# Extra matmuls on the tensor engine while the two attention pipelines fill (layer 0 and layer 1)

A Trainium2 kernel in raw Bass, reviewed for correctness before it was run.

## The reference

~~~python
import numpy as np
import jax
import jax.numpy as jnp
def _softmax(x, axis=-1):
    return jax.nn.softmax(x, axis=axis)
def _gelu(x):
    return jax.nn.gelu(x, approximate=True)
def _silu(x):
    return jax.nn.silu(x)
def _sigmoid(x):
    return jax.nn.sigmoid(x)
def _layernorm(x, axis=-1, eps=1e-05):
    m = jnp.mean(x, axis=axis, keepdims=True)
    v = jnp.var(x, axis=axis, keepdims=True)
    return (x - m) / jnp.sqrt(v + eps)
def _scatter_add(tgt, idx, src, axis=0):
    return tgt.at[idx].add(src)
def _segment_sum(src, seg, n):
    return jax.ops.segment_sum(src, seg, n)
kernel_name = 'mk_seq_preln_d2_jaxref_r8_228978'
def setup_inputs(seed: int=0):
    np.random.seed(seed)
    _w = jnp.asarray
    def _L0_attn_setup():
        import jax, jax.numpy as jnp
        import numpy as np
        RMS_EPS = 1e-05
        def _l2norm(t):
            return t / jnp.linalg.norm(t, axis=-1, keepdims=True)
        def _delta_rule(q, k, v, beta):
            B, H, N, Dk = q.shape
            Dv = v.shape[-1]
            qT = jnp.moveaxis(q, 2, 0)
            kT = jnp.moveaxis(k, 2, 0)
            vT = jnp.moveaxis(v, 2, 0)
            bT = jnp.moveaxis(beta, 2, 0)
            def step(S, inp):
                q_t, k_t, v_t, b_t = inp
                pred = jnp.einsum('bhk,bhkv->bhv', k_t, S)
                err = (v_t - pred) * b_t[..., None]
                S = S + jnp.einsum('bhk,bhv->bhkv', k_t, err)
                o_t = jnp.einsum('bhk,bhkv->bhv', q_t, S)
                return (S, o_t)
            S0 = jnp.zeros((B, H, Dk, Dv), q.dtype)
            _, oT = jax.lax.scan(step, S0, (qT, kT, vT, bT))
            return jnp.moveaxis(oT, 0, 2)
        key = jax.random.key(seed)
        ks = jax.random.split(key, 7)
        B, N, D, H = (8, 128, 128, 4)
        Dv = D // H
        s = lambda k, shp, fan: jax.random.normal(k, shp, jnp.float32) * (1.0 / np.sqrt(fan))
        return {'x': jax.random.normal(ks[0], (B, N, D), jnp.float32), 'Wq': s(ks[1], (D, D), D), 'Wk': s(ks[2], (D, D), D), 'Wv': s(ks[3], (D, D), D), 'Wbeta': s(ks[4], (D, H), D), 'Wo': s(ks[5], (D, D), D), 'g_norm': jnp.ones((Dv,), jnp.float32)}
    _L0_attn_in = _L0_attn_setup()
    def _L0_ffn_setup():
        import jax, jax.numpy as jnp
        import numpy as np
        B, S, H, NH, E, F = (4, 128, 128, 16, 8, 512)
        D = H // NH
        EPS = 1e-05
        def _layernorm(x, g, b):
            mu = jnp.mean(x, axis=-1, keepdims=True)
            var = jnp.var(x, axis=-1, keepdims=True)
            return (x - mu) * jax.lax.rsqrt(var + EPS) * g + b
        key = jax.random.key(seed)
        ks = jax.random.split(key, 16)
        s = 0.02
        return {'x': jax.random.normal(ks[0], (B, S, H), jnp.float32), 'ln1_g': jnp.ones((H,), jnp.float32), 'ln1_b': jnp.zeros((H,), jnp.float32), 'ln2_g': jnp.ones((H,), jnp.float32), 'ln2_b': jnp.zeros((H,), jnp.float32), 'wq': jax.random.normal(ks[1], (H, H), jnp.float32) * s, 'bq': jnp.zeros((H,), jnp.float32), 'wk': jax.random.normal(ks[2], (H, H), jnp.float32) * s, 'bk': jnp.zeros((H,), jnp.float32), 'wv': jax.random.normal(ks[3], (H, H), jnp.float32) * s, 'bv': jnp.zeros((H,), jnp.float32), 'wo': jax.random.normal(ks[4], (H, H), jnp.float32) * s, 'bo': jnp.zeros((H,), jnp.float32), 'gate_w': jax.random.normal(ks[5], (H, E), jnp.float32) * s, 'gate_b': jnp.zeros((E,), jnp.float32), 'w1': jax.random.normal(ks[6], (E, H, F), jnp.float32) * s, 'b1': jnp.zeros((E, F), jnp.float32), 'w2': jax.random.normal(ks[7], (E, F, H), jnp.float32) * s, 'b2': jnp.zeros((E, H), jnp.float32)}
    _L0_ffn_in = _L0_ffn_setup()
    def _L1_attn_setup():
        import jax, jax.numpy as jnp
        import numpy as np
        HEADS = 32
        DIM_HEAD = 32
        EPS = 1e-06
        key = jax.random.key(seed)
        k1, k2, k3 = jax.random.split(key, 3)
        b, n, dim = (2, 256, 128)
        x = jax.random.normal(k1, (b, n, dim), dtype=jnp.float32)
        w_qkv = jax.random.normal(k2, (dim, 3 * HEADS * DIM_HEAD), dtype=jnp.float32) * dim ** (-0.5)
        w_out = jax.random.normal(k3, (HEADS * DIM_HEAD, dim), dtype=jnp.float32) * dim ** (-0.5)
        b_out = jnp.zeros((dim,), dtype=jnp.float32)
        ln_gamma = jnp.ones((dim,), dtype=jnp.float32)
        ln_beta = jnp.zeros((dim,), dtype=jnp.float32)
        return {'x': x, 'w_qkv': w_qkv, 'w_out': w_out, 'b_out': b_out, 'ln_gamma': ln_gamma, 'ln_beta': ln_beta}
    _L1_attn_in = _L1_attn_setup()
    def _L1_ffn_setup():
        import jax, jax.numpy as jnp
        import numpy as np
        B, N, D = (4, 256, 128)
        SPARSITY = 0.01
        key = jax.random.key(seed)
        k1, k2, k3 = jax.random.split(key, 3)
        x = jax.random.normal(k1, (B, N, D), dtype=jnp.float32)
        spatial = jax.random.normal(k2, (D, D), dtype=jnp.float32) * 0.02
        freq = jnp.fft.fft(spatial, axis=-1)
        k = int(D * SPARSITY)
        mag = jnp.abs(freq)
        kth = jax.lax.top_k(mag, k)[0][:, -1:]
        w_sparse = jnp.where(mag >= kth, freq, 0.0 + 0j)
        bias = jax.random.normal(k3, (D,), dtype=jnp.float32) * 0.01
        return {'x': x, 'w_freq_real': jnp.real(w_sparse).astype(jnp.float32), 'w_freq_imag': jnp.imag(w_sparse).astype(jnp.float32), 'bias': bias}
    _L1_ffn_in = _L1_ffn_setup()
    _d = {'L0_attn_x': _L0_attn_in['x'], 'L0_attn_Wq': _L0_attn_in['Wq'], 'L0_attn_Wk': _L0_attn_in['Wk'], 'L0_attn_Wv': _L0_attn_in['Wv'], 'L0_attn_Wbeta': _L0_attn_in['Wbeta'], 'L0_attn_Wo': _L0_attn_in['Wo'], 'L0_attn_g_norm': _L0_attn_in['g_norm'], 'L0_ffn_ln1_g': _L0_ffn_in['ln1_g'], 'L0_ffn_ln1_b': _L0_ffn_in['ln1_b'], 'L0_ffn_ln2_g': _L0_ffn_in['ln2_g'], 'L0_ffn_ln2_b': _L0_ffn_in['ln2_b'], 'L0_ffn_wq': _L0_ffn_in['wq'], 'L0_ffn_bq': _L0_ffn_in['bq'], 'L0_ffn_wk': _L0_ffn_in['wk'], 'L0_ffn_bk': _L0_ffn_in['bk'], 'L0_ffn_wv': _L0_ffn_in['wv'], 'L0_ffn_bv': _L0_ffn_in['bv'], 'L0_ffn_wo': _L0_ffn_in['wo'], 'L0_ffn_bo': _L0_ffn_in['bo'], 'L0_ffn_gate_w': _L0_ffn_in['gate_w'], 'L0_ffn_gate_b': _L0_ffn_in['gate_b'], 'L0_ffn_w1': _L0_ffn_in['w1'], 'L0_ffn_b1': _L0_ffn_in['b1'], 'L0_ffn_w2': _L0_ffn_in['w2'], 'L0_ffn_b2': _L0_ffn_in['b2'], 'L1_attn_w_qkv': _L1_attn_in['w_qkv'], 'L1_attn_w_out': _L1_attn_in['w_out'], 'L1_attn_b_out': _L1_attn_in['b_out'], 'L1_attn_ln_gamma': _L1_attn_in['ln_gamma'], 'L1_attn_ln_beta': _L1_attn_in['ln_beta'], 'L1_ffn_w_freq_real': _L1_ffn_in['w_freq_real'], 'L1_ffn_w_freq_imag': _L1_ffn_in['w_freq_imag'], 'L1_ffn_bias': _L1_ffn_in['bias']}
    _x0 = _d['L0_attn_x']
    _d['L0_attn_x'] = jax.random.normal(jax.random.fold_in(jax.random.key(seed), 1), (8, 512, 128), dtype=_x0.dtype)
    del _x0
    return _d
def reference(L0_attn_x, L0_attn_Wq, L0_attn_Wk, L0_attn_Wv, L0_attn_Wbeta, L0_attn_Wo, L0_attn_g_norm, L0_ffn_ln1_g, L0_ffn_ln1_b, L0_ffn_ln2_g, L0_ffn_ln2_b, L0_ffn_wq, L0_ffn_bq, L0_ffn_wk, L0_ffn_bk, L0_ffn_wv, L0_ffn_bv, L0_ffn_wo, L0_ffn_bo, L0_ffn_gate_w, L0_ffn_gate_b, L0_ffn_w1, L0_ffn_b1, L0_ffn_w2, L0_ffn_b2, L1_attn_w_qkv, L1_attn_w_out, L1_attn_b_out, L1_attn_ln_gamma, L1_attn_ln_beta, L1_ffn_w_freq_real, L1_ffn_w_freq_imag, L1_ffn_bias):
    def _L0_attn_ref(x, Wq, Wk, Wv, Wbeta, Wo, g_norm):
        import jax, jax.numpy as jnp
        import numpy as np
        RMS_EPS = 1e-05
        def _l2norm(t):
            return t / jnp.linalg.norm(t, axis=-1, keepdims=True)
        def _delta_rule(q, k, v, beta):
            B, H, N, Dk = q.shape
            Dv = v.shape[-1]
            qT = jnp.moveaxis(q, 2, 0)
            kT = jnp.moveaxis(k, 2, 0)
            vT = jnp.moveaxis(v, 2, 0)
            bT = jnp.moveaxis(beta, 2, 0)
            def step(S, inp):
                q_t, k_t, v_t, b_t = inp
                pred = jnp.einsum('bhk,bhkv->bhv', k_t, S)
                err = (v_t - pred) * b_t[..., None]
                S = S + jnp.einsum('bhk,bhv->bhkv', k_t, err)
                o_t = jnp.einsum('bhk,bhkv->bhv', q_t, S)
                return (S, o_t)
            S0 = jnp.zeros((B, H, Dk, Dv), q.dtype)
            _, oT = jax.lax.scan(step, S0, (qT, kT, vT, bT))
            return jnp.moveaxis(oT, 0, 2)
        B, N, D = x.shape
        H = Wbeta.shape[1]
        Dk = Wq.shape[1] // H
        Dv = Wv.shape[1] // H
        split = lambda t, d: t.reshape(B, N, H, d).transpose(0, 2, 1, 3)
        q = _l2norm(split(x @ Wq, Dk))
        k = _l2norm(split(x @ Wk, Dk))
        v = split(x @ Wv, Dv)
        beta = jax.nn.sigmoid(x @ Wbeta).transpose(0, 2, 1)
        o = _delta_rule(q, k, v, beta)
        o = o * jax.lax.rsqrt(jnp.mean(o * o, axis=-1, keepdims=True) + RMS_EPS) * g_norm
        o = o.transpose(0, 2, 1, 3).reshape(B, N, H * Dv)
        return o @ Wo
    def _L0_ffn_ref(x, ln1_g, ln1_b, ln2_g, ln2_b, wq, bq, wk, bk, wv, bv, wo, bo, gate_w, gate_b, w1, b1, w2, b2):
        import jax, jax.numpy as jnp
        import numpy as np
        B, S, H, NH, E, F = (4, 128, 128, 16, 8, 512)
        D = H // NH
        EPS = 1e-05
        def _layernorm(x, g, b):
            mu = jnp.mean(x, axis=-1, keepdims=True)
            var = jnp.var(x, axis=-1, keepdims=True)
            return (x - mu) * jax.lax.rsqrt(var + EPS) * g + b
        b, s, h = x.shape
        hn = _layernorm(x, ln1_g, ln1_b)
        q = (hn @ wq + bq).reshape(b, s, NH, D).transpose(0, 2, 1, 3)
        k = (hn @ wk + bk).reshape(b, s, NH, D).transpose(0, 2, 1, 3)
        v = (hn @ wv + bv).reshape(b, s, NH, D).transpose(0, 2, 1, 3)
        scores = jnp.einsum('bhqd,bhkd->bhqk', q, k) / jnp.sqrt(jnp.float32(D))
        attn = jax.nn.softmax(scores, axis=-1)
        o = jnp.einsum('bhqk,bhkd->bhqd', attn, v)
        o = o.transpose(0, 2, 1, 3).reshape(b, s, h)
        x = x + (o @ wo + bo)
        hn2 = _layernorm(x, ln2_g, ln2_b).reshape(-1, h)
        logits = hn2 @ gate_w + gate_b
        idx = jnp.argmax(logits, axis=-1)
        mid = jax.nn.relu(jnp.einsum('th,ehf->etf', hn2, w1) + b1[:, None, :])
        y = jnp.einsum('etf,efh->eth', mid, w2) + b2[:, None, :]
        moe = y[idx, jnp.arange(hn2.shape[0])]
        return x + moe.reshape(b, s, h)
    def _L1_attn_ref(x, w_qkv, w_out, b_out, ln_gamma, ln_beta):
        import jax, jax.numpy as jnp
        import numpy as np
        HEADS = 32
        DIM_HEAD = 32
        EPS = 1e-06
        b, n, dim = x.shape
        scale = DIM_HEAD ** (-0.5)
        qkv = x @ w_qkv
        qkv = qkv.reshape(b, n, 3, HEADS, DIM_HEAD)
        qkv = jnp.transpose(qkv, (2, 0, 3, 1, 4))
        q, k, v = (qkv[0], qkv[1], qkv[2])
        dots = jnp.einsum('bhnd,bhmd->bhnm', q, k) * scale
        attn = jax.nn.softmax(dots, axis=-1)
        out = jnp.einsum('bhnm,bhmd->bhnd', attn, v)
        out = jnp.transpose(out, (0, 2, 1, 3)).reshape(b, n, HEADS * DIM_HEAD)
        out = out @ w_out + b_out
        mu = jnp.mean(out, axis=-1, keepdims=True)
        var = jnp.mean((out - mu) ** 2, axis=-1, keepdims=True)
        out = (out - mu) / jnp.sqrt(var + EPS) * ln_gamma + ln_beta
        return out
    def _L1_ffn_ref(x, w_freq_real, w_freq_imag, bias):
        import jax, jax.numpy as jnp
        import numpy as np
        B, N, D = (4, 256, 128)
        SPARSITY = 0.01
        w = jax.lax.complex(w_freq_real, w_freq_imag)
        x_freq = jnp.fft.fft(x, axis=-1)
        y_freq = jnp.einsum('bnd,do->bno', x_freq, w)
        y = jnp.real(jnp.fft.ifft(y_freq, axis=-1))
        return y + bias
    x = L0_attn_x
    x = x + _L0_attn_ref(_layernorm(x, axis=-1), L0_attn_Wq, L0_attn_Wk, L0_attn_Wv, L0_attn_Wbeta, L0_attn_Wo, L0_attn_g_norm)
    x = x + _L0_ffn_ref(_layernorm(x, axis=-1), L0_ffn_ln1_g, L0_ffn_ln1_b, L0_ffn_ln2_g, L0_ffn_ln2_b, L0_ffn_wq, L0_ffn_bq, L0_ffn_wk, L0_ffn_bk, L0_ffn_wv, L0_ffn_bv, L0_ffn_wo, L0_ffn_bo, L0_ffn_gate_w, L0_ffn_gate_b, L0_ffn_w1, L0_ffn_b1, L0_ffn_w2, L0_ffn_b2)
    x = x + _L1_attn_ref(_layernorm(x, axis=-1), L1_attn_w_qkv, L1_attn_w_out, L1_attn_b_out, L1_attn_ln_gamma, L1_attn_ln_beta)
    x = x + _L1_ffn_ref(_layernorm(x, axis=-1), L1_ffn_w_freq_real, L1_ffn_w_freq_imag, L1_ffn_bias)
    return x
_drawn_inputs = setup_inputs
def setup_inputs(seed=0):
    import zlib
    import numpy as np
    out = dict(_drawn_inputs(seed))
    spreads = {'L0_attn_g_norm': (1.0, 0.2),
     'L0_ffn_ln1_g': (1.0, 0.6),
     'L0_ffn_ln1_b': (0.0, 0.8),
     'L0_ffn_ln2_g': (1.0, 0.56),
     'L0_ffn_ln2_b': (0.0, 0.482),
     'L0_ffn_bq': (0.0, 0.8),
     'L0_ffn_bk': (0.0, 0.8),
     'L0_ffn_bv': (0.0, 0.294),
     'L0_ffn_bo': (0.0, 0.1),
     'L0_ffn_gate_b': (0.0, 0.1),
     'L0_ffn_b1': (0.0, 0.458),
     'L0_ffn_b2': (0.0, 0.1),
     'L1_attn_b_out': (0.0, 0.1),
     'L1_attn_ln_gamma': (1.0, 0.2),
     'L1_attn_ln_beta': (0.0, 0.1)}
    factors = {'L0_ffn_wq': 8.0, 'L0_ffn_wk': 8.0, 'L0_ffn_wv': 6.508, 'L1_ffn_bias': 8.0}
    for name, (base, spread) in spreads.items():
        noise = np.random.default_rng([zlib.crc32(name.encode()), seed]).standard_normal(out[name].shape)
        drawn = base * np.exp(spread * noise) if base else spread * noise
        out[name] = jnp.asarray(drawn.astype(out[name].dtype))
    for name, factor in factors.items():
        out[name] = (out[name] * factor).astype(out[name].dtype)
    return out
~~~

## The kernel before

This version passed the check below.

Parts that the change does not touch are left out, as marked.

~~~python
from contextlib import ExitStack
import numpy as np
import concourse.bass as bass
from concourse import mybir
F32 = mybir.dt.float32
F16 = mybir.dt.float16
ALU = mybir.AluOpType
ACT = mybir.ActivationFunctionType
AX = mybir.AxisListType.X
P = 128
B, N, D = 8, 512, 128
NT = N // P
T = B * NT
def phase_semaphores(nc, ctx, tag):
    held = []
    def clear():
        nc.clear_and_free_semaphores(held)
        nc.all_engine_barrier()
    def new(name):
        held.append(nc.alloc_semaphore(name=name + tag))
        return held[-1]
    ctx.callback(clear)
# ... lines 23 to 49 left out
HA, DA = 4, 32
CH = N // DA
LB = DA // 2
LN_EPS = 1e-5
RMS_EPS = 1e-5
NORM_GROUPS = ((0, 1), (1, 4), (4, B))
def over_chunks(mask):
    return mask[:, :].unsqueeze(1).broadcast_to([P, CH, DA])
def delta_front(nc, g, ins, scratch):
    with ExitStack() as ctx:
        sb = lambda name, shape: ctx.enter_context(nc.sbuf_tensor(name, shape, F32))
        sem = phase_semaphores(nc, ctx, "_a")
        pb = lambda name, *shape: ctx.enter_context(nc.psum_tensor(name + "_ps_a", [P, *shape], F32))
# ... lines 63 to 87 left out
        N_BUILT = 5 + 2 * HA
# ... lines 89 to 164 left out
        def _(dve):
# ... lines 166 to 232 left out
            def invert(half, rows):
                batches = slice(half * B // 2, (half + 1) * B // 2)
                for i in rows:
# ... lines 236 to 239 left out
                    settle()
                    row = dve.tensor_reduce(inv[:, batches, 0:i, i], terms[:, :, 0:i, 0:i], AX, ALU.add, negate=True)
                    if i == LB - 1:
                        row.then_inc(inv_ready[half], 1)
# ... lines 244 to 337 left out
        def _(pe):
# ... lines 339 to 345 left out
            def project(b):
# ... lines 347 to 350 left out
                for n, (bank, lhsT) in enumerate(zip((q_bank, k_bank, beta_bank, v_bank), weights)):
                    if b >= 1:
                        pe.wait_ge(sems[n], taken[n])
                    pe.matmul(bank[:, :], lhsT, xnT[:, b % 2, :], start=True, stop=True).then_inc(proj_ps.sem, 1)
            def grams(b):
                pe.wait_ge(kqT_ready.sem, kqT_ready.made(b, 0))
                if b >= 1:
                    pe.wait_ge(gram_sb.sem, gram_sb.made(b - 1, 0))
                for c in range(CH):
                    for h in range(HA):
                        rows = slice(h * DA, (h + 1) * DA)
                        last = pe.matmul(gram_bank[rows, c // (CH // 2), c % (CH // 2) * 2 * DA:(c % (CH // 2) + 1) * 2 * DA],
                                         g.kqT[rows, b, c, 0, :], g.kqT[rows, b, c, :, :], start=True, stop=True)
                last.then_inc(gram_ps.sem, 1)
            pe.wait_ge(built, N_BUILT)
# ... lines 366 to 384 left out
def delta_solve(nc, g, scratch):
    with ExitStack() as ctx:
        sb = lambda name, shape: ctx.enter_context(nc.sbuf_tensor(name, shape, F32))
        sem = phase_semaphores(nc, ctx, "_s")
        pb = lambda name: ctx.enter_context(nc.psum_tensor(name + "_ps_s", [P, 4, N], F32))
# ... lines 390 to 397 left out
        HC = CH // 2
        UNITS = [(e, i) for e in range(2) for i in range(2)]
# ... lines 400 to 405 left out
        def _(pe):
            def chunks(bank, e, i, lhsT, rhs, ready):
                for c in range(i * HC, (i + 1) * HC):
                    for h in range(HA):
                        rows = slice(h * DA, (h + 1) * DA)
                        last = pe.matmul(half(bank, e, i)[rows, c - i * HC, :], lhsT[rows, e, c, :], rhs(rows, c), start=True, stop=True)
                last.then_inc(ready.sem, 1)
            def solve(pair):
# ... lines 414 to 430 left out
        def _(pool):
# ... lines 432 to 438 left out
            for pair in range(B // 2):
                for e in range(2):
                    if pair:
                        pool.wait_ge(y_ps.sem, y_ps.made(pair - 1, 2 * e + 1))
                    pool.tensor_copy(rhs[:, e, :, :], g.rhs[:, 2 * pair + e, :, :]).then_inc(rhs_staged.sem, 1)
                    if not pair:
                        weigh(pair, e)
                for e in range(2):
# ... lines 447 to 477 left out
def delta_scan(nc, g, ins):
    with ExitStack() as ctx:
        sb = lambda name, shape: ctx.enter_context(nc.sbuf_tensor(name, shape, F32))
        sem = phase_semaphores(nc, ctx, "_r")
        pb = lambda name: ctx.enter_context(nc.psum_tensor(name + "_ps_r", [P, B, DA], F32))
# ... lines 483 to 497 left out
        def _(pe):
            def heads(bank, lhsT, rhs, start, stop):
# ... lines 500 to 503 left out
                return last
            always, never = lambda b: True, lambda b: False
            last_batch = lambda b: b == B - 1
            def read(c, s):
# ... lines 508 to 554 left out
def delta_out(nc, g):
    with ExitStack() as ctx:
        sb = lambda name, shape: ctx.enter_context(nc.sbuf_tensor(name, shape, F32))
        sem = phase_semaphores(nc, ctx, "_o")
        out_bank = [ctx.enter_context(nc.psum_tensor(f"out{i}_ps_o", [P, NT, D], F32)) for i in range(2)]
# ... lines 560 to 610 left out
        def _(pe):
            for b in range(B):
# ... lines 613 to 615 left out
                for k in range(NT):
                    last = pe.matmul(out_bank[b % 2][:, k, :], oT[:, b % 2, k * NT:(k + 1) * NT, :], g.wo_a[:, :], start=True, stop=True)
                last.then_inc(out_ps.sem, 1)
class Attention:
    def __init__(self, name, heads, width, pairs):
# ... lines 621 to 624 left out
        self.scale = float(width) ** -0.5
        assert len(pairs) * width <= SHIFT_ROW and HG * HEAD_ROWS == P and width <= HEAD_ROWS
HG = 4
HEAD_ROWS = P // HG
SHIFT_ROW = 96
RING = 4
EXP_LAG, PV_LAG, OUT_LAG = 2, 3, 4
TILES = HG * NT
L0_ATT = Attention("l0", 16, 8, ((0, 0), (0, 1), (0, 2), (1, 0), (1, 1), (2, 0)))
L1_ATT = Attention("l1", 32, 32, ((0, 0), (0, 1), (1, 0)))
def open_ring(nc, g, a, ctx):
    sem = phase_semaphores(nc, ctx, "_ring1")
    sb = lambda name, shape, dt=F32: ctx.enter_context(nc.sbuf_tensor(f"{name}_{a.name}", shape, dt))
    r = g.ring = Shared()
    r.qs, r.ks = [sb(f"{n}_stack", [P, RING, HG, N], F16) for n in ("q", "k")]
    r.vs = sb("v_ring", [P, RING, NT, HG, a.width])
    r.loaded, r.v_loaded = [[sem(f"{n}{s}") for s in range(RING)] for n in ("loaded", "v_loaded")]
    r.parts_stored, r.v_stored = [sem(f"parts_stored{i}") for i in range(QK_TILES)], sem("v_stored")
def load_group(eng, g, a, scratch, n, slot):
    W = a.width
    for r, parts in enumerate(a.pairs):
        for side, stack in enumerate((g.ring.qs, g.ring.ks)):
            eng.dma_start(stack[r * W:(r + 1) * W, slot, :, :],
                          scratch.qk[side, n, :, :, parts[side], :].rearrange("h d t -> d h t")).then_inc(g.ring.loaded[slot], 16)
L1_EPS = 1e-6
MAXT_AT, SHIFT_AT = 2, 4
VALUES_AT, VALUES_COPY_AT = (1, 4, 7, 11), 11
HALVES_ADD_AT = (2, 4)
SUMS_AT, SUMS_COPY_AT, SUMST_AT = 7, 7, (9, 9)
INVERSE_AT, INVERSE_ROWS_AT, INVERSET_AT, NORMALISE_AT = 9, 11, (13, 15), 0
OUT_AT = (3, 5, 13, 15)
BESIDE_ACT = ({(0, at): ("sum", 0, k) for k, at in enumerate((2, 5, 9, 14))}
              | {(1, at): ("square", 0, k) for k, at in enumerate((1, 5, 9, 13))}
              | {(3, 5): ("shift", 0, 0), (3, 9): ("normal", 0, 0), (3, 14): ("normal", 0, 1), (4, 2): ("normal", 0, 2), (4, 5): ("normal", 0, 3)}
              | {(6, at): ("sum", 1, k) for k, at in enumerate((2, 5, 9, 14))}
              | {(7, at): ("square", 1, k) for k, at in enumerate((2, 5, 9, 14))}
              | {(10, 5): ("shift", 1, 0)})
BESIDE_POOL = {(2, 3): ("power", 0), (4, 3): ("gamma", 0), (5, 2): ("residual", 0), (8, 3): ("power", 1)}
BESIDE_FIRST, BESIDE_SECOND = 7, 6
def open_norms(nc, g, ctx):
    sem = phase_semaphores(nc, ctx, "_norms")
    sb = lambda name, shape: ctx.enter_context(nc.sbuf_tensor(f"{name}_norms", shape, F32))
    made = lambda name, per=1: Product(sem(name), per)
    r = g.norms = Shared()
    r.minus_mean, r.squares, r.var_eps, r.rstd, r.shift = [sb(n, [P, 2, T]) for n in ("minus_mean", "squares", "var_eps", "rstd", "shift")]
    r.junk = sb("junk", [P, D])
    both = lambda name, per=1: [made(f"{name}{i}", per) for i in range(2)]
    r.summed, r.squared, r.var_ready, r.rstd_ready, r.shift_ready = both("summed", NT), both("squared", NT), both("var_ready"), both("rstd_ready"), both("shift_ready")
    r.normal, r.scaled, r.whole = made("normal", NT), made("scaled"), made("whole")
def beside(table, n, at, U):
    for (groups, place), (step, i, *tile) in table.items():
        b, over = divmod(n - groups - OUT_LAG, U)
        if place == at and over == 0 and 1 <= b <= (BESIDE_FIRST, BESIDE_SECOND)[i]:
            yield (b - 1, step, i, *tile)
def attention(nc, g, a, scratch, w_out, out, addend):
    W, M, U = a.width, a.total, a.groups
    with ExitStack() as ctx:
        sb = lambda name, shape, dt=F32: ctx.enter_context(nc.sbuf_tensor(f"{name}_{a.name}", shape, dt))
        sem = phase_semaphores(nc, ctx, "_" + a.name)
        pb = lambda name: ctx.enter_context(nc.psum_tensor(f"{name}_{a.name}", [P, N], F32))
        max_ps, exp_ps = [pb(f"max{i}") for i in range(3)], [pb(f"exp{i}") for i in range(2)]
        pv_bank, sums_bank, y_bank = pb("pv_bank"), pb("sums_bank"), pb("y_bank")
        qs, ks, vs, loaded, v_loaded = g.ring.qs, g.ring.ks, g.ring.vs, g.ring.loaded, g.ring.v_loaded
        probs = sb("probs", [P, 2, HG, NT, N])
        part_sums = sb("part_sums", [P, 2, HG, 2, N])
# ... lines 690 to 711 left out
        def max_bank(n, at):
            return max_ps[(n * TILES + at) % 3]
        assert len(a.pairs) * W == SHIFT_ROW
        block = ctx.enter_context(nc.Block())
        @block.sync
        def _(sp):
# ... lines 718 to 725 left out
            def step(turn, s):
                first = turn * U + s == 0
                if exists(turn, s + 1, 0) and not first:
                    load(turn, s + 1)
                if exists(turn, s, 0) and not first:
                    if exists(turn, s, RING):
                        sp.wait_ge(pv_ps.sem, pv_ps.made(turn * U + s - RING, 0))
                    load_values(sp, g, scratch, turn * U + s, s % RING)
                if exists(turn, s, 1):
                    sp.wait_ge(shift_ready.sem, shift_ready.made(turn * U + s - 1, 0))
                    for k in range(NT):
                        sp.dma_start(qs[SHIFT_ROW:SHIFT_ROW + HG, (s - 1) % RING, :, k * P:(k + 1) * P],
                                     shift[k * HG:(k + 1) * HG, (s - 1) % 2, :].unsqueeze(1).broadcast_to([HG, HG, P])
                                     ).then_inc(shifted[(s - 1) % RING], 16)
# ... lines 740 to 742 left out
        def _(pool):
# ... lines 744 to 759 left out
            def step(turn, s):
                if not exists(turn, s, EXP_LAG):
                    for h in range(HG):
                        norms_beside(turn * U + s, h)
                    return
                m, i = turn * U + s - EXP_LAG, (s - EXP_LAG) % 2
                for h in range(HG):
                    norms_beside(turn * U + s, h)
# ... lines 768 to 810 left out
        def _(act):
# ... lines 812 to 836 left out
            def step(turn, s):
                n = turn * U + s
                for at in range(TILES):
                    if exists(turn, s, EXP_LAG):
                        m, i = n - EXP_LAG, (s - EXP_LAG) % 2
                        act.wait_ge(score_tile.sem, score_tile.made(m, at))
                        if at == 0 and exists(turn, s, EXP_LAG + 2):
                            act.wait_ge(pv_ps.sem, pv_ps.made(m - 2, 0))
                        act.activation(probs[:, i, at // NT, at % NT, :], exp_ps[at % 2][:, :], ACT.Exp,
                                       scale=a.scale).then_inc(prob_tile.sem, 1)
                    if at == SUMS_COPY_AT and exists(turn, s, PV_LAG):
# ... lines 848 to 861 left out
                        act.activation(shift[:, (s - 1) % 2, :], sums_bank[0:TILES, 0:P], ACT.Copy,
                                       scale=-1.0).then_inc(shift_ready.sem, 1)
                    norms_beside(n, at)
            for n in range(M + OUT_LAG):
                step(n // U, n % U)
        @block.tensor
        def _(pe):
            pe.wait_ge(cleared, 1)
            def step(turn, s):
                n = turn * U + s
                for at in range(TILES):
                    h, k = at // NT, at % NT
                    if exists(turn, s, 0):
                        if at == 0:
                            pe.wait_ge(loaded[s % RING], nth(turn, s, 16 * n_loads))
                        if at >= 3:
                            pe.wait_ge(max_taken.sem, max_taken.made(n, at - 3))
                        elif exists(turn, s, 1):
                            pe.wait_ge(max_taken.sem, max_taken.made(n - 1, TILES + at - 3))
                        pe.matmul(max_bank(n, at)[:, :], qs[0:SHIFT_ROW, s % RING, h, k * P:(k + 1) * P],
                                  ks[0:SHIFT_ROW, s % RING, h, :], start=True, stop=True).then_inc(max_tile.sem, 1)
                    if exists(turn, s, EXP_LAG):
                        m, slot = n - EXP_LAG, (s - EXP_LAG) % RING
                        if at == 0:
                            pe.wait_ge(shifted[slot], nth(turn, s - EXP_LAG, 16 * NT))
                        if at >= 2:
                            pe.wait_ge(prob_tile.sem, prob_tile.made(m, at - 2))
                        elif exists(turn, s, EXP_LAG + 1):
                            pe.wait_ge(prob_tile.sem, prob_tile.made(m - 1, TILES + at - 2))
                        pe.matmul(exp_ps[at % 2][:, :], ks[0:SHIFT_ROW + HG, slot, h, k * P:(k + 1) * P],
                                  qs[0:SHIFT_ROW + HG, slot, h, :], start=True, stop=True).then_inc(score_tile.sem, 1)
                    if at == MAXT_AT and exists(turn, s, 1):
                        pe.wait_ge(max_taken.sem, max_taken.made(n - 1, TILES - 1))
                        if exists(turn, s, OUT_LAG):
                            pe.wait_ge(oT_ready.sem, oT_ready.made(n - OUT_LAG, 0))
                        pe.transpose(sums_bank[0:TILES, 0:P], maxima[:, (s - 1) % 2, :, :], g.ident[:, :]).then_inc(maxT_ps.sem, 1)
                    if at in OUT_AT and exists(turn, s, OUT_LAG):
                        group = (s - OUT_LAG) % U
                        if at == OUT_AT[0]:
                            pe.wait_ge(oT_ready.sem, oT_ready.made(n - OUT_LAG, 0))
                            if group == 0:
                                pe.wait_ge(y_taken.sem, turn + (s - OUT_LAG) // U + 1)
                        for j in [j for j in range(NT) if OUT_AT[j] == at]:
                            ins = pe.matmul(y_bank[:, j * D:(j + 1) * D], oT[:, s % 2, j * P:(j + 1) * P], w_out[:, group, :],
                                            start=(group == 0 and j == 0), stop=(group == U - 1 and j == NT - 1))
                        if at == OUT_AT[-1]:
                            ins.then_inc(y_ps.sem, 1)
                    if not exists(turn, s, PV_LAG):
                        continue
                    m, i, slot = n - PV_LAG, (s - PV_LAG) % 2, (s - PV_LAG) % RING
                    for j in [j for j in range(NT) if VALUES_AT[j] == at]:
                        if j == 0:
                            pe.wait_ge(v_loaded[slot], nth(turn, s - PV_LAG, 16))
                            pe.wait_ge(prob_tile.sem, prob_tile.made(m, TILES - 1))
                            if exists(turn, s, OUT_LAG):
                                pe.wait_ge(pv_sb.sem, pv_sb.made(m - 1, 0))
                        for hh in range(HG):
                            ins = pe.matmul(pv_bank[hh * HEAD_ROWS:hh * HEAD_ROWS + W, :], vs[:, slot, j, hh, :],
                                            probs[:, i, hh, j, :], start=(j == 0), stop=(j == NT - 1))
                        if j == NT - 1:
                            ins.then_inc(pv_ps.sem, 1)
                    if at == SUMS_AT:
                        pe.wait_ge(key_sum.sem, key_sum.made(m, HG // 2 - 1))
                        pe.wait_ge(key_sum2.sem, key_sum2.made(m, HG // 2 - 1))
                        if exists(turn, s, 1):
                            pe.wait_ge(shift_ready.sem, shift_ready.made(n - 1, 0))
                        for hh in range(HG):
                            ins = pe.matmul(sums_bank[hh * HEAD_ROWS:(hh + 1) * HEAD_ROWS, :], ones[:, :], part_sums[:, i, hh, 0, :],
                                            start=True, stop=True)
                        ins.then_inc(sums_ps.sem, 1)
                    if at in SUMST_AT:
# ... lines 933 to 948 left out
HALVES = 2
PAIR_ROWS = 64
L0_ROWS = len(L0_ATT.pairs) * L0_ATT.width
L0_PAIRS = TILES // HALVES
L0_STORES = ((0, slice(0, 3), 0, 3), (1, slice(5, 6), 0, 1),
             (0, slice(3, 5), 1, 2), (1, slice(3, 5), 0, 1),
# ... lines 955 to 959 left out
def open_ring_l0(nc, g, ctx):
    a = L0_ATT
    sem = phase_semaphores(nc, ctx, "_ring0")
    sb = lambda name, shape, dt=F32: ctx.enter_context(nc.sbuf_tensor(name + "_l0", shape, dt))
    r = g.ring = Shared()
    r.qs, r.ks = [sb(f"{n}_stack", [P, RING, HG // HALVES, N], F16) for n in ("q", "k")]
    r.vs = sb("v_ring", [P, RING, NT, HG, L0_V])
    r.loaded, r.v_loaded = [[sem(f"{n}{s}") for s in range(RING)] for n in ("loaded", "v_loaded")]
    r.parts_stored, r.v_stored = [[sem(f"{n}{i}") for i in range(2)] for n in ("parts_stored", "v_stored")]
def load_group_l0(eng, g, scratch, n, slot):
    for side, stack in enumerate((g.ring.qs, g.ring.ks)):
        for half in range(HALVES):
            rows = scratch.stack[side, n].rearrange("(a f) d r t -> f (d r) a t", f=HALVES)[half]
            eng.dma_start(stack[half * PAIR_ROWS:half * PAIR_ROWS + L0_ROWS, slot, :, :], rows).then_inc(g.ring.loaded[slot], 16)
def load_values(eng, g, scratch, n, slot):
    eng.dma_start(g.ring.vs[:, slot, :, :, :], scratch.v[n]).then_inc(g.ring.v_loaded[slot], 16)
# ... lines 976 to 979 left out
def attention_l0(nc, g, scratch):
    a = L0_ATT
    W, M, U, HH = a.width, a.total, a.groups, HG // HALVES
    assert U == RING and L0_ROWS < PAIR_ROWS and OUT_LAG <= U
    with ExitStack() as ctx:
        sb = lambda name, shape, dt=F32: ctx.enter_context(nc.sbuf_tensor(name + "_l0", shape, dt))
        sem = phase_semaphores(nc, ctx, "_l0")
        pb = lambda name, *shape: ctx.enter_context(nc.psum_tensor(name + "_l0", [P, *shape], F32))
        max_ps, exp_ps = [pb(f"max{i}", N) for i in range(3)], [pb(f"exp{i}", N) for i in range(3)]
        pv_bank, misc = pb("pv_bank", N), pb("misc", N)
        qs, ks, vs, loaded, v_loaded = g.ring.qs, g.ring.ks, g.ring.vs, g.ring.loaded, g.ring.v_loaded
        probs = sb("probs", [P, 2, HG, NT, N])
        maxima, shift = sb("maxima", [P, 2, HALVES, NT, HH]), sb("shift", [TILES, 2, P], F16)
        pv = sb("pv", [P, N])
        inv_sums, o, oT = sb("inv_sums", [P, NT, HG]), sb("o", [P, NT, U, HG, W]), sb("oT", [P, N])
        cleared = sem("cleared")
        shifted = [sem(f"shifted{s}") for s in range(RING)]
        made = lambda name, per=1: Product(sem(name), per)
        max_tile, max_taken = made("max_tile", TILES), made("max_taken", TILES)
        maxT_ps, shift_ready = made("maxT_ps"), made("shift_ready")
        score_tile, prob_tile = made("score_tile", TILES), made("prob_tile", TILES)
        pv_ps, pv_sb, pvT_ps, inv_ready, o_ready = made("pv_ps"), made("pv_sb"), made("pvT_ps"), made("inv_ready"), made("o_ready")
        oT_ps, oT_sb, y_ps, y_taken = made("oT_ps"), made("oT_sb"), made("y_ps"), made("y_taken")
        def exists(turn, s, lag):
            return 0 <= turn * U + s - lag < M
        def nth(turn, s, unit):
            return (turn + s // RING + 1) * unit
        def bank(n, at):
            return (n * TILES + at) % 3
        def closes_batch(turn, s, lag):
            return (s - lag) % U == U - 1 and exists(turn, s, lag)
        block = ctx.enter_context(nc.Block())
        @block.sync
        def _(sp):
            for i in range(2):
                sp.wait_ge(g.ring.parts_stored[i], 16 * len(L0_STORES) * (B // 2))
                sp.wait_ge(g.ring.v_stored[i], 16 * (B // 2))
            def load(turn, s):
                slot = s % RING
                if exists(turn, s, RING):
                    sp.wait_ge(score_tile.sem, score_tile.made(turn * U + s - RING, TILES - 1))
                load_group_l0(sp, g, scratch, turn * U + s, slot)
            def step(turn, s):
                first = turn * U + s == 0
                if exists(turn, s + 1, 0) and not first:
                    load(turn, s + 1)
                if exists(turn, s, 0) and not first:
                    if exists(turn, s, RING):
                        sp.wait_ge(pv_ps.sem, pv_ps.made(turn * U + s - RING, 0))
                    load_values(sp, g, scratch, turn * U + s, s % RING)
                if exists(turn, s, 1):
                    sp.wait_ge(shift_ready.sem, shift_ready.made(turn * U + s - 1, 0))
                    for half in range(HALVES):
                        row = half * PAIR_ROWS + L0_ROWS
                        for k in range(NT):
                            at = (half * NT + k) * HH
                            sp.dma_start(qs[row:row + HH, (s - 1) % RING, :, k * P:(k + 1) * P],
                                         shift[at:at + HH, (s - 1) % 2, :].unsqueeze(1).broadcast_to([HH, HH, P])
                                         ).then_inc(shifted[(s - 1) % RING], 16)
# ... lines 1039 to 1041 left out
        def _(dve):
            dve.memset(pv_bank[:, :], 0.0).then_inc(cleared, 1)
            def step(turn, s):
                n = turn * U + s
                for p in range(L0_PAIRS):
                    hh, k = p // NT, p % NT
                    if exists(turn, s, 0):
                        for half in range(HALVES):
                            at = HALVES * p + half
                            dve.wait_ge(max_tile.sem, max_tile.made(n, at))
                            dve.reduce_max(maxima[:, s % 2, half, k, hh:hh + 1], max_ps[bank(n, at)][:, :], AX).then_inc(max_taken.sem, 1)
                    if p == L0_INVERSE_AT and exists(turn, s, OUT_LAG):
                        group = (s - OUT_LAG) % U
# ... lines 1055 to 1070 left out
        def _(act):
            def step(turn, s):
                n = turn * U + s
                for p in range(L0_PAIRS):
                    hh, k = p // NT, p % NT
                    for half in range(HALVES):
                        at = HALVES * p + half
                        if exists(turn, s, EXP_LAG):
                            m, i = n - EXP_LAG, (s - EXP_LAG) % 2
                            act.wait_ge(score_tile.sem, score_tile.made(m, at))
                            if at == 0 and exists(turn, s, EXP_LAG + 2):
                                act.wait_ge(pv_ps.sem, pv_ps.made(m - 2, 0))
                            act.activation(probs[:, i, HALVES * hh + half, k, :], exp_ps[bank(m, at)][:, :], ACT.Exp,
                                           scale=a.scale).then_inc(prob_tile.sem, 1)
                        if at == L0_COPY_AT and exists(turn, s, OUT_LAG):
# ... lines 1086 to 1099 left out
        def _(pe):
# ... lines 1101 to 1103 left out
                    pe.wait_ge(o_ready.sem, o_ready.made(turn * U + s - OUT_LAG - 1, 0))
                if closes_batch(turn, s, OUT_LAG + 1):
                    pe.wait_ge(oT_sb.sem, turn - 1)
                if closes_batch(turn, s, OUT_LAG + 2):
                    pe.wait_ge(y_taken.sem, turn - 1)
            def step(turn, s):
                n = turn * U + s
                for p in range(L0_PAIRS):
                    hh, k = p // NT, p % NT
                    if exists(turn, s, 0):
                        if p == 0:
                            pe.wait_ge(loaded[s % RING], nth(turn, s, 16 * 2 * HALVES))
                        for half in range(HALVES):
                            at = HALVES * p + half
                            if at >= 3:
                                pe.wait_ge(max_taken.sem, max_taken.made(n, at - 3))
                            elif exists(turn, s, 1):
                                pe.wait_ge(max_taken.sem, max_taken.made(n - 1, TILES + at - 3))
                            rows = slice(half * PAIR_ROWS, half * PAIR_ROWS + L0_ROWS)
                            pe.matmul(max_ps[bank(n, at)][:, :], qs[rows, s % RING, hh, k * P:(k + 1) * P], ks[rows, s % RING, hh, :],
                                      start=True, stop=True).then_inc(max_tile.sem, 1)
                    if exists(turn, s, EXP_LAG):
                        m, slot = n - EXP_LAG, (s - EXP_LAG) % RING
                        if p == 0:
                            pe.wait_ge(shifted[slot], nth(turn, s - EXP_LAG, 16 * HALVES * NT))
                        for half in range(HALVES):
                            at = HALVES * p + half
                            if at >= 3:
                                pe.wait_ge(prob_tile.sem, prob_tile.made(m, at - 3))
                            elif exists(turn, s, EXP_LAG + 1):
                                pe.wait_ge(prob_tile.sem, prob_tile.made(m - 1, TILES + at - 3))
                            rows = slice(half * PAIR_ROWS, half * PAIR_ROWS + L0_ROWS + HH)
                            pe.matmul(exp_ps[bank(m, at)][:, :], ks[rows, slot, hh, k * P:(k + 1) * P], qs[rows, slot, hh, :],
                                      start=True, stop=True).then_inc(score_tile.sem, 1)
                    if p == L0_MAXT_AT and exists(turn, s, 1):
                        pe.wait_ge(max_taken.sem, max_taken.made(n - 1, TILES - 1))
                        misc_read(turn, s)
                        pe.transpose(misc[0:TILES, 0:P], maxima[:, (s - 1) % 2, :, :, :], g.ident[:, :]).then_inc(maxT_ps.sem, 1)
                    if p == L0_VALUEST_AT and exists(turn, s, OUT_LAG):
                        pe.wait_ge(pv_sb.sem, pv_sb.made(n - OUT_LAG, 0))
                        if exists(turn, s, 1):
                            pe.wait_ge(shift_ready.sem, shift_ready.made(n - 1, 0))
                        else:
                            misc_read(turn, s)
                        for j in range(NT):
                            ins = pe.transpose(misc[:, j * P:(j + 1) * P], pv[:, j * P:(j + 1) * P], g.ident[:, :])
                        ins.then_inc(pvT_ps.sem, 1)
# ... lines 1151 to 1155 left out
                    if p == L0_OUT_AT and closes_batch(turn, s, OUT_LAG + 1):
# ... lines 1157 to 1159 left out
                        for j in range(NT):
                            ins = pe.matmul(misc[:, j * D:(j + 1) * D], oT[:, j * P:(j + 1) * P], g.wo[:, :], start=True, stop=True)
                        ins.then_inc(y_ps.sem, 1)
                    if exists(turn, s, PV_LAG):
# ... lines 1164 to 1178 left out
PREP_GROUPS = ((0, 1), (1, 4), (4, B))
def prep_l0(nc, g, ins, scratch):
    a = L0_ATT
    with ExitStack() as ctx:
        sb = lambda name, shape, dt=F32: ctx.enter_context(nc.sbuf_tensor(name + "_c", shape, dt))
        sem = phase_semaphores(nc, ctx, "_c")
        pb = lambda name: [ctx.enter_context(nc.psum_tensor(f"{name}{i}_ps_c", [P, N], F32)) for i in range(2)]
# ... lines 1186 to 1209 left out
        def _(sp):
# ... lines 1211 to 1219 left out
            for half in range(HALVES):
                row = half * PAIR_ROWS + L0_ROWS
                sp.dma_start(g.ring.ks[row:row + HG // HALVES, :, :, :],
                             picks[:, :, :].unsqueeze(1).broadcast_to([HG // HALVES, RING, HG // HALVES, N])).then_inc(picked, 16)
            for b in range(B):
# ... lines 1225 to 1377 left out
        def _(pe):
# ... lines 1379 to 1385 left out
            def projections(b):
# ... lines 1387 to 1389 left out
                for s, bank in enumerate((q_bank, k_bank)):
                    pe.matmul(bank[b % 2][:, :], w[:, s, :], hT[:, b % 2, :], start=True, stop=True).then_inc(qk_ps.sem, 1)
                if b >= 2:
                    pe.wait_ge(v_ready.sem, v_ready.made(b - 2, 0))
                for k in range(NT):
                    last = pe.matmul(v_bank[b % 2][:, k * D:(k + 1) * D], hT[:, b % 2, k * P:(k + 1) * P], w[:, 2, :], start=True, stop=True)
                last.then_inc(v_ps.sem, 1)
            transposes(0)
# ... lines 1398 to 1403 left out
E_, F_ = 8, 512
FT = F_ // P
ROUTES = T + E_
REGION = B * N + P
ROW = D + 1
DEPTH, SLOTS = 4, 8
W_REST_AT = 4
def moe(nc, g, ins, scratch):
    I32, U32 = mybir.dt.int32, mybir.dt.uint32
    with ExitStack() as ctx:
        sb = lambda name, shape, dt=F32: ctx.enter_context(nc.sbuf_tensor(name + "_e", shape, dt))
        sem = phase_semaphores(nc, ctx, "_e")
        pb = lambda name: ctx.enter_context(nc.psum_tensor(name + "_ps_e", [P, N], F32))
# ... lines 1417 to 1492 left out
        def _(pool):
# ... lines 1494 to 1504 left out
            pool.affine_select(out=upto[:, :, :], in_=upto[:, :, :], compare_op=ALU.is_ge, fill=0.0, base=0,
                               pattern=[[1, E_], [-1, E_]], channel_multiplier=0).then_inc(built, 1)
            exact = dict(allow_small_or_imprecise_dtypes=True, channel_multiplier=0)
            pool.iota(pref[:, :, :], pattern=[[0, NT], [-1, E_]], base=E_, **exact).then_inc(built, 1)
            pool.iota(region[:, :], pattern=[[REGION, E_]], base=0, **exact).then_inc(built, 1)
# ... lines 1510 to 1686 left out
        def _(pe):
# ... lines 1688 to 1696 left out
            def score(b):
# ... lines 1698 to 1700 left out
                for k in range(NT):
                    last = pe.matmul(logits_bank[:, k * E_:(k + 1) * E_], hT[:, b % 2, k * P:(k + 1) * P], gate_w[:, :], start=True, stop=True)
                last.then_inc(logits_ps.sem, 1)
            def rank(b):
# ... lines 1705 to 1708 left out
                pe.matmul(rank_bank[:, 0:NT * E_], below[:, :], choice[:, at, :], start=True, stop=False)
                pe.matmul(rank_bank[:, 0:NT * E_], ones[:, :], before[:, at, :], start=False, stop=True).then_inc(rank_ps.sem, 1)
            for i in range(B + 1):
                if i >= 1:
# ... lines 1713 to 1715 left out
                if i >= 1:
                    rank(i - 1)
            pe.matmul(logits_bank[:, 0:E_], ones[:, :], before[:, T, :], start=True, stop=True).then_inc(counted, 1)
            pe.wait_ge(experts_in, 64)
            pe.wait_ge(table_ready, 1)
# ... lines 1721 to 1726 left out
            def first_product(i):
# ... lines 1728 to 1730 left out
                pe.matmul(mid_bank[i % 2][:, :].unsqueeze(1), oneT[:, i % 2, :], w1[:, bass.ds(expert[i], 1), :], start=True,
                          stop=True).then_inc(mid_ps.sem, 1)
                fetch(i + 1)
            def fetch(i):
# ... lines 1735 to 1764 left out
QK_TILES = 2 * L1_ATT.heads * L1_ATT.width // P
V_HALVES = L1_ATT.heads * L1_ATT.width // N
QKV = 3 * L1_ATT.heads * L1_ATT.width
W_PIECES = QKV // N
ROW_SCALE, W_SCALE = 64.0, 256.0
PRODUCT_SCALE = 1.0 / (ROW_SCALE * W_SCALE)
V_BY_DVE = (1, 4)
SUM_GROUPS = ((0, 1), (1, 2), (2, 4), (4, 6), (6, B))
MOMENTS_AT = {0: 2, 1: 3, 3: 4}
def prep_l1(nc, g, ins, scratch):
    a = L1_ATT
    with ExitStack() as ctx:
        sb = lambda name, shape, dt=F32: ctx.enter_context(nc.sbuf_tensor(name + "_g", shape, dt))
        sem = phase_semaphores(nc, ctx, "_g")
        pb = lambda name: ctx.enter_context(nc.psum_tensor(name + "_ps_g", [P, N], F32))
        xnT_bank, bank = [pb(f"xnT{i}") for i in range(2)], [pb(f"ring{i}") for i in range(6)]
        R = len(bank)
# ... lines 1782 to 1955 left out
        def _(pe):
            cos, sin, msin = (fourier[:, i, :] for i in range(3))
            def filter_halves():
# ... lines 1959 to 1961 left out
                pe.matmul(filter_bank[:, D:2 * D], wf[:, 1, :], cos, start=True, stop=False)
                pe.matmul(filter_bank[:, D:2 * D], wf[:, 0, :], msin, start=False, stop=True).then_inc(half_ps, 1)
            def filter_whole():
                pe.wait_ge(half_sb, 1)
                pe.matmul(filter_bank[:, 0:D], spectrum[:, 0, :], cos, start=True, stop=False)
                pe.matmul(filter_bank[:, 0:D], spectrum[:, 1, :], msin, start=False, stop=True).then_inc(filter_ps, 1)
            def transposes(b):
                if b == 1:
# ... lines 1970 to 2008 left out
def post_l1(nc, g, out):
    with ExitStack() as ctx:
        sb = lambda name, shape, dt=F32: ctx.enter_context(nc.sbuf_tensor(name + "_h", shape, dt))
        sem = phase_semaphores(nc, ctx, "_h")
        pb = lambda name: [ctx.enter_context(nc.psum_tensor(f"{name}{s}_ps_h", [P, N], F32)) for s in range(2)]
# ... lines 2014 to 2148 left out
def program(nc, ins, out):
    with ExitStack() as ctx:
        g = Shared()
        sb = lambda name, shape: ctx.enter_context(nc.sbuf_tensor(name, shape, F32))
        dram = lambda name, shape, dt=F32: nc.dram_tensor("scratch_" + name, shape, dt, kind="Internal").ap()
# ... lines 2154 to 2156 left out
        g.passed = ctx.enter_context(nc.semaphore("passed"))
        with ExitStack() as delta:
            sb_delta = lambda name, *shape: delta.enter_context(nc.sbuf_tensor(name, [P, *shape], F32))
# ... lines 2160 to 2180 left out
        g.w_qkv = [ctx.enter_context(nc.sbuf_tensor(f"w_qkv{i}", [P, QKV], F16)) for i in range(2)]
        with ExitStack() as ffn:
            sb_ffn = lambda name, shape: ffn.enter_context(nc.sbuf_tensor(name, shape, F32))
# ... lines 2184 to 2205 left out
_INS = ['L0_attn_x', 'L0_attn_Wq', 'L0_attn_Wk', 'L0_attn_Wv', 'L0_attn_Wbeta', 'L0_attn_Wo', 'L0_attn_g_norm',
# ... lines 2207 to 2213 left out
def kernel(**inputs):
# ... lines 2215 to 2219 left out
    ins = {name: nc.dram_tensor(f"in_{name}_dram", arrays[f"in_{name}_dram"].shape, F32, kind="ExternalInput").ap()
           for name in _INS + ["fourier"]}
    out = nc.dram_tensor("out_0_dram", (B, N, D), F32, kind="ExternalOutput").ap()
# ... lines 2223 to 2226 left out
~~~

## The change

In the first `EXP_LAG` groups of each attention phase the tensor engine has only the max matmuls and, in the second group, one transpose of the maxima to run, so it idles and its clock may stay throttled. The change issues extra matmuls in that window, on operands already loaded for the max matmuls, and sends the results to the exponent banks, which have no user yet. The first real score matmul overwrites each bank with `start=True`, so the extra products are discarded. In layer 0, where score matmuls run on two row halves of the array, a semaphore `filled` makes the first score matmul wait until every extra matmul has finished.

~~~diff
--- before.py
+++ after.py
@@ -652,8 +652,9 @@
 HALVES_ADD_AT = (2, 4)
 SUMS_AT, SUMS_COPY_AT, SUMST_AT = 7, 7, (9, 9)
 INVERSE_AT, INVERSE_ROWS_AT, INVERSET_AT, NORMALISE_AT = 9, 11, (13, 15), 0
 OUT_AT = (3, 5, 13, 15)
+IDLE_FILL, IDLE_WIDTH = 2, 384
 BESIDE_ACT = ({(0, at): ("sum", 0, k) for k, at in enumerate((2, 5, 9, 14))}
               | {(1, at): ("square", 0, k) for k, at in enumerate((1, 5, 9, 13))}
               | {(3, 5): ("shift", 0, 0), (3, 9): ("normal", 0, 0), (3, 14): ("normal", 0, 1), (4, 2): ("normal", 0, 2), (4, 5): ("normal", 0, 3)}
               | {(6, at): ("sum", 1, k) for k, at in enumerate((2, 5, 9, 14))}
@@ -879,8 +880,12 @@
                         elif exists(turn, s, 1):
                             pe.wait_ge(max_taken.sem, max_taken.made(n - 1, TILES + at - 3))
                         pe.matmul(max_bank(n, at)[:, :], qs[0:SHIFT_ROW, s % RING, h, k * P:(k + 1) * P],
                                   ks[0:SHIFT_ROW, s % RING, h, :], start=True, stop=True).then_inc(max_tile.sem, 1)
+                        if not exists(turn, s, EXP_LAG):
+                            for f in range(IDLE_FILL):
+                                pe.matmul(exp_ps[f % 2][:, 0:IDLE_WIDTH], qs[0:SHIFT_ROW, s % RING, h, k * P:(k + 1) * P],
+                                          ks[0:SHIFT_ROW, s % RING, h, 0:IDLE_WIDTH], start=True, stop=True)
                     if exists(turn, s, EXP_LAG):
                         m, slot = n - EXP_LAG, (s - EXP_LAG) % RING
                         if at == 0:
                             pe.wait_ge(shifted[slot], nth(turn, s - EXP_LAG, 16 * NT))
@@ -999,8 +1004,9 @@
         maxT_ps, shift_ready = made("maxT_ps"), made("shift_ready")
         score_tile, prob_tile = made("score_tile", TILES), made("prob_tile", TILES)
         pv_ps, pv_sb, pvT_ps, inv_ready, o_ready = made("pv_ps"), made("pv_sb"), made("pvT_ps"), made("inv_ready"), made("o_ready")
         oT_ps, oT_sb, y_ps, y_taken = made("oT_ps"), made("oT_sb"), made("y_ps"), made("y_taken")
+        filled = sem("filled")
         def exists(turn, s, lag):
             return 0 <= turn * U + s - lag < M
         def nth(turn, s, unit):
             return (turn + s // RING + 1) * unit
@@ -1121,12 +1127,18 @@
                                 pe.wait_ge(max_taken.sem, max_taken.made(n - 1, TILES + at - 3))
                             rows = slice(half * PAIR_ROWS, half * PAIR_ROWS + L0_ROWS)
                             pe.matmul(max_ps[bank(n, at)][:, :], qs[rows, s % RING, hh, k * P:(k + 1) * P], ks[rows, s % RING, hh, :],
                                       start=True, stop=True).then_inc(max_tile.sem, 1)
+                        if not exists(turn, s, EXP_LAG):
+                            for f in range(2 * IDLE_FILL):
+                                pe.matmul(exp_ps[f % 3][:, 0:IDLE_WIDTH], qs[0:L0_ROWS, s % RING, hh, k * P:(k + 1) * P],
+                                          ks[0:L0_ROWS, s % RING, hh, 0:IDLE_WIDTH], start=True, stop=True).then_inc(filled, 1)
                     if exists(turn, s, EXP_LAG):
                         m, slot = n - EXP_LAG, (s - EXP_LAG) % RING
                         if p == 0:
                             pe.wait_ge(shifted[slot], nth(turn, s - EXP_LAG, 16 * HALVES * NT))
+                            if not exists(turn, s, EXP_LAG + 1):
+                                pe.wait_ge(filled, 2 * IDLE_FILL * EXP_LAG * L0_PAIRS)
                         for half in range(HALVES):
                             at = HALVES * p + half
                             if at >= 3:
                                 pe.wait_ge(prob_tile.sem, prob_tile.made(m, at - 3))
~~~

## The check

The check is the build for the chip, then a run in the instruction-level simulator with its race detector on. The run must end, and the outputs must be finite and agree with the reference within bounds. The ways it can end:

A. it passes
B. a data race: two accesses to the same memory (SBUF, PSUM or DRAM) that nothing orders, a PSUM bank conflict among them
C. a semaphore race: a wait that different increments can meet, or an increment or clear that is not ordered with a wait and can change what the wait sees
D. deadlock or hang: instructions wait on each other for ever, whether the build finds the cycle, the simulator stops, or the run times out
E. NaN or inf turns up in an output or on the way
F. wrong values: finite, but they differ from the reference by more than the check allows
G. a read of memory that was never written or still holds another tile's data, or an access out of bounds
H. the build refuses the kernel: no space, an operand or instruction that the hardware rules do not allow, or a check of the builder such as low-precision accumulation
I. the chip stops the program with an error

## The review, before the run

**When the new code runs.** In both kernels the extra matmuls sit under `exists(turn, s, 0)` and `not exists(turn, s, EXP_LAG)`. With `EXP_LAG = 2` and n < M this leaves n = 0 and n = 1. Near the end of the run n - 2 is still below M wherever n < M, so the drain adds none. Layer 1's own `exists` is not shown and is taken to match layer 0's.

**Count of `filled` (layer 0).** `L0_PAIRS = 16 // 2 = 8`. The fill block is inside the `p` loop but outside `for half`, so it issues `2 * IDLE_FILL = 4` matmuls per pair. That gives 2 × 8 × 4 = 64 increments. The wait is `2 * IDLE_FILL * EXP_LAG * L0_PAIRS` = 64. It is reached only at n = 2, p = 0 (`exists(EXP_LAG)` and not `exists(EXP_LAG + 1)`). All 64 increments come earlier in the same engine's program, so the wait cannot deadlock and no other increment can meet it. `sem("filled")` belongs to the phase and is cleared with the rest.

**Exponent banks, PE against PE, layer 0.** The fills use rows 0:48, the lower 64-row tile, and write `exp_ps[f % 3]`. The first half-1 score uses rows 64:114 and writes `exp_ps[1]`. The Trainium skill's PSUM page says different row tiles must not write one bank together, so program order alone would be weak here. The `filled` wait stands before both halves and closes it. Fills against fills share one row tile and run in order. The interleaved half-1 max matmuls write `max_ps`, which are other banks.

**Exponent banks, PE against PE, layer 1.** There is no semaphore here, and this is the place that deserves the least trust. Fills use rows 0:96 and scores rows 0:100. Both need the full 128-row tile, so no second row tile is in play, and matmuls start and complete in program order (the Trainium skill, TensorE page). The kernel already relies on this: `pv_bank` accumulates over j into the same bytes with no wait, and `grams` covers many matmuls with `last.then_inc`. One difference remains, since these are repeated `start=True` overwrites of unread data instead of accumulation.

**Exponent banks, PE against ACT.** ACT first reads them after `score_tile.made(0, at)`. That increment belongs to a score matmul issued after every fill. No visible code reads or writes `exp_ps` in n = 0, 1. The previous phase's PSUM users are behind its closing `nc.all_engine_barrier()`, the same protection the n = 0 max banks use.

**Operands.** The fills read what the max matmuls just read, after `pe.wait_ge(loaded[s % RING], ...)`, so nothing unwritten is touched. The shift DMAs write rows 96:100 in layer 1, and 48:50 and 112:114 in layer 0. The fills stop at rows 96 and 48, so the bytes are disjoint.

Layer 0 reloads slots 0 and 1 only after `score_tile.made(n - RING, TILES - 1)`, which follows the `filled` wait. Layer 1's `load` is not shown. If it holds a slot until its scores are done, as layer 0's does, in-order completion covers the fill reads.

**Values.** Each score matmul writes all 512 columns with `start=True`, clearing the bank's written bits and overwriting the 384 filled columns. No stale sum survives. The fill products are a subset of the max scores, so they are finite.

**Build.** The output is 128 × 384 fp32, inside one 2 KiB bank. Operands are fp16 pairs with equal contraction rows, starting at partition 0. There is one more semaphore and 128 more matmuls. `IDLE_WIDTH` and `IDLE_FILL` are module constants defined before use.

**Other waits.** No existing semaphore gains or loses an increment. The fills only delay later PE instructions and wait on nothing themselves.

Chances: A 0.88, B 0.07, C 0.01, D 0.01, E 0.003, F 0.01, G 0.005, H 0.01, I 0.002.

Forecast: A

## The result

The version passed the check. It also gave the right result on a Trainium2 chip.

## An earlier try

An earlier version of this change failed with a data race:

~~~text
PsumBankConflict: PSUM bank conflict (core 0): PE WRITE(exp1_l0) and the earlier PE WRITE(exp1_l0) both use PSUM bank 4, partitions 0-31, and nothing orders them: the earlier instruction is PE instruction #4367 and engine PE is only synchronized with PE instructions through #4364. PSUM collision: two Tensor Engine matmuls from different row tiles (stationary operands at SBUF partitions 0 and 64, tiling mode 64x128) write the same PSUM bank quadrant (partitions 0-127 and 0-127) without ordering. The PE array runs different row tiles of one tiling mode concurrently; on trn2 this is NRT error 1004 (PSUM_COLLISION) at 4 or more fp32 columns per matmul and silently wrong sums at 1-2 columns. Order the two with a semaphore wait, or put them on different banks. (neuron-cc's scheduler fences such pairs, in a pass concourse does not run; Tile serializes the accesses to each PSUM bank.)
Prior Instruction I-6859 :  PE Matmult out=[dt.float32@exp1_l0_set:[[512, 128], [1, 384]]] in=[dt.float16@k_stack_l0_set+1536:[[4096, 48], [1, 384]], dt.float16@q_stack_l0_set+1920:[[4096, 48], [1, 128]]] start_tensor_calc=True stop_tensor_calc=True tile_size=(64, 128) tile_position=(0, 0) 
[cut]
~~~

From that version to this one:

~~~diff
--- before.py
+++ after.py
@@ -999,18 +999,19 @@
         inv_sums, o, oT = sb("inv_sums", [P, NT, HG]), sb("o", [P, NT, U, HG, W]), sb("oT", [P, N])
         cleared = sem("cleared")
         shifted = [sem(f"shifted{s}") for s in range(RING)]
         made = lambda name, per=1: Product(sem(name), per)
         max_tile, max_taken = made("max_tile", TILES), made("max_taken", TILES)
         maxT_ps, shift_ready = made("maxT_ps"), made("shift_ready")
         score_tile, prob_tile = made("score_tile", TILES), made("prob_tile", TILES)
         pv_ps, pv_sb, pvT_ps, inv_ready, o_ready = made("pv_ps"), made("pv_sb"), made("pvT_ps"), made("inv_ready"), made("o_ready")
         oT_ps, oT_sb, y_ps, y_taken = made("oT_ps"), made("oT_sb"), made("y_ps"), made("y_taken")
+        filled = sem("filled")
         def exists(turn, s, lag):
             return 0 <= turn * U + s - lag < M
         def nth(turn, s, unit):
             return (turn + s // RING + 1) * unit
         def bank(n, at):
             return (n * TILES + at) % 3
         def closes_batch(turn, s, lag):
             return (s - lag) % U == U - 1 and exists(turn, s, lag)
         block = ctx.enter_context(nc.Block())
@@ -1124,23 +1125,25 @@
                                 pe.wait_ge(max_taken.sem, max_taken.made(n, at - 3))
                             elif exists(turn, s, 1):
                                 pe.wait_ge(max_taken.sem, max_taken.made(n - 1, TILES + at - 3))
                             rows = slice(half * PAIR_ROWS, half * PAIR_ROWS + L0_ROWS)
                             pe.matmul(max_ps[bank(n, at)][:, :], qs[rows, s % RING, hh, k * P:(k + 1) * P], ks[rows, s % RING, hh, :],
                                       start=True, stop=True).then_inc(max_tile.sem, 1)
                         if not exists(turn, s, EXP_LAG):
                             for f in range(2 * IDLE_FILL):
                                 pe.matmul(exp_ps[f % 3][:, 0:IDLE_WIDTH], qs[0:L0_ROWS, s % RING, hh, k * P:(k + 1) * P],
-                                          ks[0:L0_ROWS, s % RING, hh, 0:IDLE_WIDTH], start=True, stop=True)
+                                          ks[0:L0_ROWS, s % RING, hh, 0:IDLE_WIDTH], start=True, stop=True).then_inc(filled, 1)
                     if exists(turn, s, EXP_LAG):
                         m, slot = n - EXP_LAG, (s - EXP_LAG) % RING
                         if p == 0:
                             pe.wait_ge(shifted[slot], nth(turn, s - EXP_LAG, 16 * HALVES * NT))
+                            if not exists(turn, s, EXP_LAG + 1):
+                                pe.wait_ge(filled, 2 * IDLE_FILL * EXP_LAG * L0_PAIRS)
                         for half in range(HALVES):
                             at = HALVES * p + half
                             if at >= 3:
                                 pe.wait_ge(prob_tile.sem, prob_tile.made(m, at - 3))
                             elif exists(turn, s, EXP_LAG + 1):
                                 pe.wait_ge(prob_tile.sem, prob_tile.made(m - 1, TILES + at - 3))
                             rows = slice(half * PAIR_ROWS, half * PAIR_ROWS + L0_ROWS + HH)
                             pe.matmul(exp_ps[bank(m, at)][:, :], ks[rows, slot, hh, k * P:(k + 1) * P], qs[rows, slot, hh, :],
                                       start=True, stop=True).then_inc(score_tile.sem, 1)
~~~

## Which parts matter

Each of these was run through the same check:

- the change without its part at lines 883 to 883 (from `if exists(turn, s, EXP_LAG):`) of the kernel before: passed the check
- the change without its part at lines 1125 to 1125 (from `if exists(turn, s, EXP_LAG):`) of the kernel before: deadlocked ("DeadlockException: Deadlock detected! / simulate(): machine quiescent with 64 timeline(s) still parked — deadlock: /   core 0 I-10357: parked on SemWait { wait: SyncWait { sync_type: semaphore, id: 96, ant_name: Some("barrier_Pool_Activation_PE_DVE_SP_gather"), wait_mode: sem_ge_imm, wait_value: Some(4), wait_reg: None }, receive_overhead_ns: 8 }")

## Why

**Layer 0, fills against the first score matmuls on the upper half.** This is the risky place, and the earlier try decides it. The fills use `qs[0:L0_ROWS, ...]`, rows 0:48, so their row tile starts at partition 0. The score matmul at `at = 1` uses rows 64:114 and writes `exp_ps[bank(0, 1)]`, which is `exp_ps[1]`. The fill with `f = 1` writes that bank too.

The earlier try had the same fills without `filled`, and the detector refused it. The stationary operands were at "SBUF partitions 0 and 64", the bank was `exp1_l0`, and nothing ordered the two.

The printed prior instruction can be placed. A row of the stack is `RING * 2 * 512 = 4096` elements. Offset 1536 is slot 1, `hh = 1`, and offset 1920 adds 384, so `k = 3`. That is the last pair, p = 7, of group n = 1.

The `max_taken` waits would explain why an early fill was not named. At n = 2, p = 0 the engine waits for `max_taken.made(1, 14)`. DVE takes that tile only after max matmul 14 of n = 1, which is issued before the last pair's fills. Fills of earlier pairs were thus already behind a semaphore, and the last four were not. This matches "only synchronized with PE instructions through #4364" if waits carry no number, which is an inference.

The new wait covers all of them. Each of 8 pairs in 2 groups issues 4 fills with `.then_inc(filled, 1)`, which makes 64. The line `pe.wait_ge(filled, 2 * IDLE_FILL * EXP_LAG * L0_PAIRS)` asks for 64 and stands before both score halves. Having all 64 means all fills have completed.

**The count must be exact on the high side.** The run without the layer-0 fill block kept the wait, and it deadlocked. In code order the `filled` wait at n = 2 comes first and the barrier later. The printed line shows only a gather waiting for 4 at the barrier. It follows from the code that PE stops at `filled` and never reaches that barrier; the tool text does not name that wait. Any slip giving fewer than 64 increments, such as looping over `range(IDLE_FILL)`, would stop at the same line (not run).

**Layer 1, fills against scores.** No semaphore is added. Fills contract over rows 0:96 and scores over rows 0:100. Both start at partition 0 and are too tall for a 64-row tile, so the conflict between different row tiles does not arise and program order is enough. The check accepted it, and the run without these fills passed as well, so they affect neither correctness nor any count.

**Values.** The score matmul writes all 512 columns with `start=True`, so the 384 filled columns are overwritten. Such a matmul clears the written bits of the bank in the quadrants it writes, and overwrites. In the code shown, ACT reads an exponent bank only after `score_tile`, which is incremented by score matmuls issued after all the fills.

**Operands.** The shift DMAs write rows 48:50 and 112:114 in layer 0 and 96:100 in layer 1. The fills stop at rows 48 and 96. In layer 0, slot 0 is loaded again only after `score_tile.made(0, TILES - 1)`.

**Not settled.** No run keeps the increments and drops only the wait, or tries a smaller count. No time was shown, so nothing says whether the fills warm the clock.

## On a chip

The version gave the right result on a Trainium2 chip, so agreement with the simulator is shown for that run. Whether the extra matmuls lift the clock throttle or save time is open: no timing is shown, and the Trainium skill's TensorE page says the activity window is free-running, so the point of transition varies between runs.

## The review in hindsight

The forecast was right. The step that decided it was the layer-0 paragraph: "program order alone would be weak here. The `filled` wait stands before both halves and closes it." It named the row tiles at partitions 0 and 64 and the bank `exp_ps[1]`, which is the pair the detector reported in the earlier try without that wait. The count of 2 × 8 × 4 = 64 was also needed, since the run without the layer-0 fills hung with the wait left in place.

The review gave least trust to layer 1, where no semaphore was added, and closed it by noting that both operand heights need the full row tile. The check bears that out. The review did not notice that the `max_taken` waits already order every fill except those of the last pair, so the new wait is needed only for that tail. This changes nothing in the verdict.

## What to carry to other kernels

When extra matmuls are sent to a PSUM bank, compare the start partition and height of their operands with those of the later matmuls into that bank. Different row tiles of one tiling mode can run concurrently, and writing the same quadrant of one bank from both needs a semaphore wait or an explicit drain between them even on the same engine, as the earlier try showed; within one row tile, program order passed here. When a wait for a fixed count is added, multiply out every loop around the increment, because a wait left without its increments hung the kernel.
